# A change to a kernel

A Trainium2 kernel in raw Bass. Each change is traced through the code before it is run; then its result is given, and at the end why.

## The kernel

This version passes the check below. Parts that the changes do not touch are left out, as marked.

~~~python
from contextlib import ExitStack
import concourse.bass as bass
from concourse import mybir
F32 = mybir.dt.float32
BF16 = mybir.dt.bfloat16
I32 = mybir.dt.int32
ALU = mybir.AluOpType
ACT = mybir.ActivationFunctionType
AX_X = mybir.AxisListType.X
P = 128
BIG = 1.0e30
def gnn_layer(nc, x, src, dst, etype, w_q, w_k, w_v, attn_bias, out_w, out_b, gamma, beta, out):
    N, HID = x.shape
    E = src.shape[0]
    R, H, _, D = w_q.shape
    RH = R * H
    TILES = -(-N // P)
    NPAD = TILES * P
    LASTN = N - (TILES - 1) * P
    ROWS = -(-E // P)
    FULL = E // P
    TAIL = E - FULL * P
    B = 4
    STEPS = -(-(ROWS + TILES - 1) // (2 * B)) * 2 * B
    NB = STEPS // B
    NI = NB // 2
# ... lines 27 to 52 stand in the diff
        def sem(name):
# ... lines 54 to 60 stand in the diff
        ident = sb("ident", [P, P])
        ones = sb("ones", [P, P])
        step_id = sb("step_id", [P, ROWT])
# ... lines 64 to 80 left out
        tile_i = sb("tile_i", [1, RROWS], I32)
        crow = sb("crow", [1, RROWS])
        cplus = sb("cplus", [1, RROWS])
# ... lines 84 to 106 stand in the diff
        shl = flat_l[:, 0:2 * ROWT * P].rearrange("p (n k e) -> p n k e", n=2, k=ROWT)
        ints = erow[:].rearrange("p k a e -> p (k a e)")
# ... lines 109 to 112 left out
        fell = sb("fell", [P, 1])
        unsorted_i = sb("unsorted_i", [1, 1], I32)
        oh_lo, oh_lo_t, dst_rep, same, below, above = (flat_a[:, n * P:(n + 1) * P] for n in range(6))
        count, prefix, start, oh_hi, here = (flat_l[:, n * TILES:(n + 1) * TILES] for n in range(5))
# ... lines 117 to 145 stand in the diff
        s = {n: sem(n) for n in (
# ... lines 147 to 158 stand in the diff
        def upto(b):
            return b + CREDIT + 1
# ... lines 161 to 169 stand in the diff
            sp.dma_start(chk[0:CHK_P - 1, CHK_C:CHK_C + 1], dst[CHK_C:E].rearrange("(p c) -> p c", c=CHK_C)[:, 0:1],
                         allow_slow_non_contiguous=True).then_inc(s["s_chk"], 16)
# ... lines 172 to 183 left out
                    sp.sem_inc(s["sp_turn"], 1)
# ... lines 185 to 188 left out
                    sp.sem_inc(s["sp_turn"], 1)
# ... lines 190 to 195 left out
            sp.wait_ge(s["sch"], DLOC_DONE)
            sp.dma_start(dflat[:, 1:ROWT * P * P + 1].rearrange("o (k p e) -> (o p) k e", k=ROWT, e=P), erf[:, 3, :, :]).then_inc(s["s_dfl"], 16)
            sp.dma_start(dflat[:, 0:1], neg5[:, 0:1]).then_inc(s["s_dfl"], 16)
            sp.dma_start(dflat[:, ROWT * P * P + 1:ROWT * P * P + 2], neg5[:, 1:2]).then_inc(s["s_dfl"], 16)
# ... lines 200 to 205 stand in the diff
                done = s["tab_out0"] if j == 0 else s["tab_out1"]
                sp.wait_ge(s["tab_dve"], len(DVE_R) * (t + 1))
                sp.sem_inc(s["sp_turn"], 1)
                sp.wait_ge(s["tab_act"], len(ACT_R) * (t + 1))
                sp.sem_inc(s["sp_turn"], 1)
# ... lines 211 to 218 left out
                    sp.sem_inc(s["sp_turn"], 1)
# ... lines 220 to 223 left out
            for t in range(TILES - 3, TILES):
# ... lines 225 to 230 stand in the diff
            sp.wait_ge(s["s_out"], 32)
        @block.gpsimd
        def _(pool):
# ... lines 234 to 236 left out
            nc.gpsimd.memset(neg5[:], -5.0e5).then_inc(s["s_pad"], 1)
# ... lines 238 to 243 stand in the diff
            nc.gpsimd.affine_select(out=ident[:], in_=ident[:], compare_op=ALU.not_equal, fill=1.0, base=0,
# ... lines 245 to 267 left out
            with pool.Fori(0, NI) as i:
                for j in range(2):
# ... lines 270 to 272 left out
                    done = s["kq0"] if j == 0 else s["kq1"]
# ... lines 274 to 276 left out
            with pool.Fori(0, NB // 4) as i:
                for q in range(4):
                    pool.wait_ge(s["vist_ready"], upto(4 * i + q))
                    pool.sem_inc(s["pool_turn"], 1)
                    for k in range(B):
                        nc.gpsimd.indirect_dma_start(vg[:, q, k, :], None, v_tab,
# ... lines 283 to 289 stand in the diff
                    act.dma_start(kst[:, j, r, HID:KW], attn_bias[r:r + 1, :].broadcast_to((P, H))).then_inc(s["s_bias"], 16)
            for n, w in ((0, w_k), (1, w_v), (2, w_q)):
                for r in range(R):
                    act.dma_start(w_all[:, r, n, :].rearrange("k (h d) -> k h d", h=H), w[r].rearrange("h k d -> k h d")).then_inc(s["s_w"], 16)
# ... lines 294 to 312 left out
            act.wait_ge(s["edges_rdy"], 1)
            def stage_indices(b, j):
                nc.scalar.copy(ist[:, j, 0, :], kidx[:, bass.ds(B * b, B)])
# ... lines 316 to 354 stand in the diff
            for q in range(2):
                stage_value_indices(q, q)
            with act.Fori(0, NB // 4) as i:
                for q in range(4):
                    b = 4 * i + q
                    act.wait_ge(s["wv_ready"], upto(b - 2))
                    act.sem_inc(s["act_turn"], 1)
# ... lines 362 to 368 stand in the diff
                    act.wait_ge(s["o_mm"], t - 1)
                nc.scalar.copy(agt[:, t % 2, :], bank[t % 2][:, 0:P]).then_inc(s["o_cp"], 1)
# ... lines 371 to 374 left out
        def _(pe):
            mm = nc.tensor.matmul
            for name in ("mlt_ready", "fb_ready", "tmax_mm", "c_ohtp", "c_ex", "c_den", "d_ohtp", "d_ex", "v_mm"):
                pe.sem_inc(s[name], CREDIT)
# ... lines 379 to 385 stand in the diff
            pe.wait_ge(s["s_const"], 4)
            pe.wait_ge(s["chk_done"], 2)
            mm(bank[0][0:1, 0:1], fell[0:CHK_P, :], ones[0:CHK_P, 0:1], start=True, stop=True).then_inc(s["fell_ps"], 1)
# ... lines 389 to 392 left out
                    pe.sem_inc(s["pe_turn"], 1)
# ... lines 394 to 400 left out
                    pe.sem_inc(s["pe_turn"], 1)
# ... lines 402 to 405 left out
                    pe.sem_inc(s["pe_turn"], 1)
                    mm(bank[2][:, 0:TILES], oh_lo_t, start, start=True, stop=True).then_inc(s["sort_rk"], 1)
            pe.wait_ge(s["sch"], CPLUS_DONE)
            mm(bank[0][:, 0:RROWS], ones[0:1, :], cplus[:], start=True, stop=True).then_inc(s["sch_ps"], 1)
            pe.wait_ge(s["sch"], ADDR_DONE)
            for n in range(2):
# ... lines 412 to 418 stand in the diff
                    pe.wait_ge(s["sch"], SHIFT_DONE)
                if n >= 2:
                    pe.wait_ge(s["tr_sb"], n - 1)
                for k in range(ROWT):
                    last = nc.tensor.transpose(bank[3 + n % 2][:, k * P:(k + 1) * P], erf[:, n, k, :], ident[:])
# ... lines 424 to 442 left out
            with pe.Fori(1, TILES // 2) as i:
                for j in range(2):
# ... lines 445 to 525 stand in the diff
                pe.sem_inc(s["pe_turn"], 1)
                for k in range(B):
                    last = mm(agg_ps[:, bass.ds(at[k], HID)], oh[:, q, k, :], prod[:, q % 2, k, :],
# ... lines 529 to 545 left out
            for t in range(TILES):
                if t >= 2:
                    pe.wait_ge(s["o_cp"], t - 1)
                nc.tensor.transpose(bank[t % 2][:, 0:P], agg[:, t, :], ident[:]).then_inc(s["o_tr"], 1)
                if t >= 1:
                    project(t - 1)
            project(TILES - 1)
# ... lines 553 to 559 stand in the diff
                    self.sem, self.n, self.base = s[name], 0, base
                def link(self, ins):
                    self.n += 1
                    ins.then_inc(self.sem, 1)
                    dve.wait_ge(self.sem, self.base + self.n)
# ... lines 565 to 628 left out
            sch = Chain("sch")
# ... lines 630 to 638 left out
                V.tensor_scalar(less[:, k, :], bank[0][:, 0:RROWS], step_id[:, k:k + 1], None, ALU.is_lt).then_inc(s["dve_turn"], 1)
# ... lines 640 to 642 left out
            sch.link(V.tensor_copy(row_i[:], row_f[:]))
            assert sch.n == ROWI_DONE
# ... lines 645 to 658 stand in the diff
            sch.link(V.tensor_tensor(erf[:, 0, :, :], erf[:, 0, :, :], esf[:, :, 2, :], ALU.add))
            sch.link(V.tensor_scalar(erf[:, 1, :, :], esf[:, :, 1, :], float(R), None, ALU.mult))
            sch.link(V.tensor_tensor(erf[:, 1, :, :], erf[:, 1, :, :], esf[:, :, 2, :], ALU.add))
            sch.link(V.tensor_copy(erf[:, 2, :, :], esf[:, :, 2, :]))
# ... lines 663 to 676 stand in the diff
            V.tensor_scalar(tpen[:], tmask[:], 1.0, BIG, ALU.subtract, ALU.mult).then_inc(s["edges_rdy"], 1)
            dve.wait_ge(s["s_wot"], 1)
            V.tensor_copy(wo_t[:], bank[7][:, 0:P]).then_inc(s["dve_turn"], 1)
            V.memset(fwd[:, 1, B * P - 1:B * P], -BIG).then_inc(s["dve_turn"], 1)
            V.memset(x_n[:, TILES - 1, :], 0.0).then_inc(s["dve_turn"], 1)
            dve.wait_ge(s["s_bias"], 32 * R)
            def table_tile(t, j, free):
                if free is not None:
                    dve.wait_ge(*free)
                for r in DVE_R:
# ... lines 687 to 689 left out
                    V.tensor_scalar(qst[:, j, r, :], bank[r][:, 2 * HID:3 * HID], SCALE, None, ALU.mult).then_inc(s["tab_dve"], 1)
            for t in range(2):
                table_tile(t, t, None)
            with dve.Fori(1, TILES // 2) as i:
# ... lines 694 to 700 stand in the diff
                last.then_inc(done, 1)
# ... lines 702 to 773 stand in the diff
                dve.wait_ge(s["v_mm"], upto(b - 2))
                dve.wait_ge(s[f"v{slot}"], landed)
# ... lines 776 to 834 left out
~~~

## The check

Each version is built for the chip and then run in the instruction-level simulator with its race detector on. The run must end, and the outputs must be finite and agree with the reference within bounds. A version can fail by a data race, a semaphore race, a deadlock, NaN or inf, wrong values, a read of memory that it has not written, or a refusal by the build. The simulator fills memory that was never written with NaN and refuses most reads of bytes that still belong to an earlier tile. The race detector takes semaphore waits and drains, with what follows from them, as order. Queue order serves between TensorE's matmuls and transposes, except in the row-tile case below; on another engine it does not order a compute instruction's write after an earlier compute instruction's read, whatever the distance. It also counts as data races, when nothing orders them, two engines on one PSUM bank and 32-partition quadrant, reads included; two matmuls from different row tiles of one tiling mode into one bank and quadrant; and two Pool instructions in which different Q7 cores both read or both write the same 16 partitions, the cores being counted from each operand's start partition. A wait on an engine's compute instruction covers its earlier compute instructions. Most reads of SBUF or PSUM bytes last written under another tensor's name are refused, padding included.

## Change 1, to the kernel above

~~~diff
--- before.py
+++ after.py
@@ -27,26 +27,29 @@
     ROWT = -(-STEPS // P)
     RROWS = ROWS + 1
     KW = HID + H
-    PERB = 12
-    TBANKS = -(-TILES // PERB)
+    LAG = 24
+    SPAN = B * (LAG - 2) - (B - 1)
+    WIN = B * RH
     SCALE = 1.0 / (D ** 0.5)
     DVE_R = list(range(0, R, 2))
     ACT_R = list(range(1, R, 2))
     CPLUS_DONE = 3
     ROWI_DONE = CPLUS_DONE + 5
-    ADDR_DONE = ROWI_DONE + 4 + 2 * (TBANKS - 1)
+    ADDR_DONE = ROWI_DONE + 4
     DLOC_DONE = ADDR_DONE + 7
     SHIFT_DONE = DLOC_DONE + 3
     CHK_P = max(p for p in range(1, P + 1) if E % p == 0)
     CHK_C = E // CHK_P
     assert CHK_C + 10 <= ROWT * 3 * P
-    assert HID == P and H * D == P and 0 < TAIL < P and B * P == 512 and PERB * RH <= 512
+    assert HID == P and H * D == P and 0 < TAIL < P and B * P == 512
+    assert LAG % 2 == 0 and SPAN + 1 < STEPS
     rec = nc.dram_tensor("edge_rows", [RROWS, 3 * P], I32).ap()
     srt = nc.dram_tensor("sorted_edge_rows", [ROWS, 3 * P], I32).ap()
     k_tab = nc.dram_tensor("k_table", [NPAD * R, KW], F32).ap()
     v_tab = nc.dram_tensor("v_table", [NPAD * R, HID], F32).ap()
     q_tab = nc.dram_tensor("q_table", [NPAD * R, HID], F32).ap()
     dflat = nc.dram_tensor("local_dst", [1, ROWT * P * P + 2], F32).ap()
+    pen_rows = nc.dram_tensor("run_penalty", [1, ROWT * P * P], F32).ap()
     with ExitStack() as ctx:
         def sb(name, shape, dt=F32):
             return ctx.enter_context(nc.sbuf_tensor(name, shape, dt))
@@ -54,7 +57,8 @@
             return ctx.enter_context(nc.semaphore(name))
         psum = ctx.enter_context(nc.psum_tensor("psum", [P, 8 * 512], F32))
         bank = [psum[:, 512 * n:512 * (n + 1)] for n in range(8)]
-        node_ps = psum[:, 5 * 512:8 * 512]
+        ml_ps, back_ps, win_t = (bank[0], bank[1]), bank[2], bank[3][:, 0:WIN]
+        turn_ps, exp_ps, win_d = (bank[4], bank[5]), bank[6], bank[7][:, 0:WIN]
         agg_ps = psum[:, 0:TILES * HID]
         iota_n = sb("iota_n", [P, P])
         iota_i = sb("iota_i", [P, P], I32)
@@ -84,23 +88,26 @@
         row_f = sb("row_f", [P, ROWT])
         row_i = sb("row_i", [P, ROWT], I32)
         tile_f = sb("tile_f", [P, ROWT])
-        ge1 = sb("ge1", [P, ROWT])
-        ge2 = sb("ge2", [P, ROWT])
         addr2 = sb("addr2", [P, ROWT, 2])
         addr_row = sb("addr_row", [1, 2, ROWT * P], I32)
+        rel_row = sb("rel_row", [1, STEPS], I32)
+        acc_row = sb("acc_row", [1, NB + 1], I32)
+        spans = sb("spans", [1, STEPS - SPAN - 1])
+        long_i = sb("long_i", [1, 2], I32)
+        zeros = sb("zeros", [1, WIN], BF16)
         erow = sb("erow", [P, ROWT, 3, P], I32)
         kidx = sb("kidx", [P, ROWT * P])
         qidx = sb("qidx", [P, ROWT * P])
         ety = sb("ety", [P, ROWT * P])
         dloc = sb("dloc", [P, ROWT * P])
-        pen = sb("pen", [P, ROWT * P])
         islast = sb("islast", [P, ROWT * P])
         tmask = sb("tmask", [P, STEPS, R])
         tpen = sb("tpen", [P, STEPS, R])
         logit = sb("logit", [P, STEPS, H])
         prob = sb("prob", [P, STEPS, H])
-        attn = sb("attn", [P, STEPS, H])
-        flat_l, flat_p, flat_a = (t[:].rearrange("p s h -> p (s h)") for t in (logit, prob, attn))
+        work = sb("work", [P, 2 * B * (KW + HID) + 2 * B * HID + 4 * B * P])
+        flat_l, flat_p = (t[:].rearrange("p s h -> p (s h)") for t in (logit, prob))
+        flat_a = work[:]
         erf = flat_p[:, 0:6 * ROWT * P].rearrange("p (n k e) -> p n k e", n=6, k=ROWT)
         esf = flat_a[:, 0:3 * ROWT * P].rearrange("p (k n e) -> p k n e", k=ROWT, n=3)
         less = flat_a[:, 3 * ROWT * P:3 * ROWT * P + ROWT * RROWS].rearrange("p (k c) -> p k c", k=ROWT)
@@ -117,29 +124,31 @@
         dst_f, lo_f, hi_f, before, rank, spot_f = (flat_l[:, 5 * TILES + n:5 * TILES + n + 1] for n in range(6))
         lo_i, hi_i, rank_i = (ints[:, CHK_C + 7 + n:CHK_C + 8 + n] for n in range(3))
         ist = sb("ist", [P, 2, 2, B], I32)
-        pst = sb("pst", [P, 2, B])
-        ring = sb("ring", [P, 2 * B * (KW + HID)])
+        ring = work[:, 0:2 * B * (KW + HID)]
         kg = ring[:, 0:2 * B * KW].rearrange("p (j b c) -> p j b c", j=2, b=B)
         qg = ring[:, 2 * B * KW:].rearrange("p (j b c) -> p j b c", j=2, b=B)
         vg = ring[:, 0:4 * B * HID].rearrange("p (j b c) -> p j b c", j=4, b=B)
-        prod = sb("prod", [P, 2, B, HID])
+        prod = work[:, 2 * B * (KW + HID):2 * B * (KW + 2 * HID)].rearrange("p (j b c) -> p j b c", j=2, b=B)
         lsum = sb("lsum", [P, 2, B, H])
         ml = sb("ml", [P, 2, B, R, H])
-        oh = sb("oh", [P, 4, B, P])
-        oht = sb("oht", [P, 2, B, P], BF16)
+        oh = work[:, 2 * B * (KW + 2 * HID):].rearrange("p (j b n) -> p j b n", j=4, b=B)
+        oht = sb("oht", [P, 2, B, P])
+        oht_v = sb("oht_v", [P, 2, B, P], BF16)
         pen_s = sb("pen_s", [RH, 2, B * P])
         fwd = sb("fwd", [RH, 2, B * P])
         fe = sb("fe", [P, 2, B, RH])
-        sel = sb("sel", [P, 2, B * R, 3 * H])
+        sel3 = sb("sel3", [P, 2, B * R, 3 * H])
+        sel = sb("sel", [P, 2, B * R, H])
         tsel = sb("tsel", [P, 2, B, H])
         zed = sb("zed", [P, 2, B, H])
         pm = sb("pm", [P, 2, B, R, H])
         att = sb("att", [P, 2, B, H])
-        node_f = sb("node_f", [P, TBANKS * 512])
-        node3 = sb("node3", [P, TBANKS * 512 // H, 3, H], BF16)
+        node_max = sb("node_max", [P, (TILES + B - 1) * RH])
+        node_sum = sb("node_sum", [P, (TILES + B - 1) * RH])
+        node3 = sb("node3", [P, TILES * R, 3, H], BF16)
         agg = logit[:].rearrange("p s h -> p (s h)")[:, 0:TILES * HID].rearrange("p (t c) -> p t c", t=TILES)
         hh = prob[:].rearrange("p s h -> p (s h)")[:, 0:TILES * HID].rearrange("p (t c) -> p t c", t=TILES)
-        sq = attn[:].rearrange("p s h -> p (s h)")[:, 0:TILES * HID].rearrange("p (t c) -> p t c", t=TILES)
+        sq = work[:, 0:TILES * HID].rearrange("p (t c) -> p t c", t=TILES)
         agt = sb("agt", [P, 2, P])
         mu = sb("mu", [P, TILES])
         var = sb("var", [P, TILES])
@@ -147,12 +156,12 @@
             "s_x s_xs0 s_xs1 s_w s_wo s_vecs s_bias s_pad s_ip s_rec s_lastd s_const s_id s_wot "
             "s_chk chk_done fell_ps flag_rdy in_order sort_mask sort_in sort_dve sort_oh sort_zero sort_cnt sort_add sort_base sort_start "
             "sort_t sort_tc sort_rk sort_spot sort_out sort_placed sort_back "
-            "sch sch_ps s_erow s_dfl s_shl addr_ps addr_rdy tr_ps tr_sb edges_rdy zero_rdy "
+            "sch sch_ps s_erow s_dfl s_shl s_prow pen0 pen1 addr_ps addr_rdy tr_ps tr_sb edges_rdy zero_rdy "
             "xt_ps xt_sb tab_mm tab_dve tab_act tab_out0 tab_out1 "
-            "ist_ready pst_ready kq0 kq1 logit_done ml_ready oh_ready mlt_ready pens_ready f_ready fb_ready fe_ready tmax_mm "
-            "nmax_rdy dve_b dve_c dve_d dve_v dve_t "
+            "ist_ready kq0 kq1 logit_done ml_ready oh_ready mlt_ready f_ready fb_ready fe_ready tmax_mm "
+            "long_rdy t_acc d_acc win_zero dve_b dve_c dve_d dve_v dve_t "
             "c_oh c_ohtp c_oht c_ex c_sel c_z c_p c_pm c_den "
-            "nden_rdy zero2 split1 split2 attn_done d_oh d_ohtp d_oht d_ex d_sel "
+            "nden_rdy split d_oh d_ohtp d_oht d_ex d_sel "
             "vist_ready v0 v1 v2 v3 wv_ready v_mm agg_rdy "
             "o_tr o_cp o_mm o_ev fin s_out sq_ask sq_got pool_turn act_turn sp_turn pe_turn dve_turn").split()}
         CREDIT = 4
@@ -161,9 +170,14 @@
         x_full = x[0:(TILES - 1) * P, :].rearrange("(t p) d -> p t d", p=P)
         out_full = out[0:(TILES - 1) * P, :].rearrange("(t p) d -> p t d", p=P)
         block = ctx.enter_context(nc.Block())
-        def addr_of(pe, which, step):
-            return pe.value_load(addr_row[0:1, which, bass.ds(step, 1)], min_val=0,
-                                 max_val=(TILES - 1) * P if which else (TBANKS - 1) * 512 + PERB * RH)
+        def pairs(engine, first, end, batch):
+            with engine.Fori(first // 2, end // 2) as i:
+                for j in range(2):
+                    batch(2 * i + j, j)
+        def short_of(engine):
+            return engine.value_load(long_i[0:1, 1:2], min_val=0, max_val=1)
+        def long_of(engine):
+            return engine.value_load(long_i[0:1, 0:1], min_val=0, max_val=1)
         @block.sync
         def _(sp):
             sp.dma_start(chk[:, 0:CHK_C], dst.rearrange("(p c) -> p c", p=CHK_P)).then_inc(s["s_chk"], 16)
@@ -200,6 +214,8 @@
             sp.wait_ge(s["s_dfl"], 48)
             sp.dma_start(shl[:, 0, :, :], dflat[:, 0:ROWT * P * P].rearrange("o (k p e) -> (o p) k e", k=ROWT, e=P)).then_inc(s["s_shl"], 16)
             sp.dma_start(shl[:, 1, :, :], dflat[:, 2:ROWT * P * P + 2].rearrange("o (k p e) -> (o p) k e", k=ROWT, e=P)).then_inc(s["s_shl"], 16)
+            sp.wait_ge(s["sch"], SHIFT_DONE)
+            sp.dma_start(pen_rows.rearrange("o (k p e) -> (o p) k e", k=ROWT, e=P), erf[:, 5, :, :]).then_inc(s["s_prow"], 16)
             def load_tile(t, j):
                 sp.dma_start(xs[:, j, :], x[bass.ds(t * P, P), :]).then_inc(s["s_xs0"] if j == 0 else s["s_xs1"], 16)
             def store_tile(t, j):
@@ -225,6 +241,16 @@
                 store_tile(t, t % 2)
             sp.dma_start(x_n[:, 0:TILES - 1, :], x_full).then_inc(s["s_x"], 16)
             sp.dma_start(x_n[0:LASTN, TILES - 1, :], x[(TILES - 1) * P:N, :]).then_inc(s["s_x"], 16)
+            def load_penalty(b, j):
+                sp.dma_start(pen_s[:, j, :], pen_rows[:, bass.ds(B * P * b, B * P)].broadcast_to((RH, B * P))).then_inc(s["pen0"] if j == 0 else s["pen1"], 16)
+            sp.wait_ge(s["s_prow"], 16)
+            load_penalty(0, 0)
+            load_penalty(1, 1)
+            with sp.Fori(0, NI - 1) as i:
+                for j in range(2):
+                    sp.wait_ge(s["f_ready"], upto(2 * i + j))
+                    sp.sem_inc(s["sp_turn"], 1)
+                    load_penalty(2 * i + j + 2, j)
             sp.wait_ge(s["fin"], 1)
             sp.dma_start(out_full, sq[:, 0:TILES - 1, :]).then_inc(s["s_out"], 16)
             sp.dma_start(out[(TILES - 1) * P:N, :], sq[0:LASTN, TILES - 1, :]).then_inc(s["s_out"], 16)
@@ -238,6 +264,7 @@
             nc.gpsimd.iota(iota_i[:], [[1, P]], base=0, channel_multiplier=0).then_inc(s["s_const"], 1)
             nc.gpsimd.iota(crow_i[:], [[1, RROWS]], base=0, channel_multiplier=0).then_inc(s["s_const"], 1)
             nc.gpsimd.iota(step_i[:], [[P, ROWT]], base=0, channel_multiplier=1).then_inc(s["s_const"], 1)
+            nc.gpsimd.memset(zeros[:], 0.0)
             nc.gpsimd.memset(ones[:], 1.0).then_inc(s["s_const"], 1)
             nc.gpsimd.memset(ident[:], 0.0).then_inc(s["s_id"], 1)
             pool.wait_ge(s["s_id"], 1)
@@ -283,7 +310,7 @@
                                                      bass.IndirectOffsetOnAxis(ap=ist[:, q // 2, q % 2, k:k + 1], axis=0)).then_inc(s[f"v{q}"], 16)
         @block.scalar
         def _(act):
-            for name in ("ist_ready", "pst_ready", "pens_ready", "fe_ready", "c_oht", "c_p", "d_oht", "vist_ready"):
+            for name in ("ist_ready", "fe_ready", "c_oht", "c_p", "d_oht", "vist_ready"):
                 act.sem_inc(s[name], CREDIT)
             for j in range(2):
                 for r in range(R):
@@ -316,39 +343,48 @@
                 nc.scalar.copy(ist[:, j, 1, :], qidx[:, bass.ds(B * b, B)]).then_inc(s["ist_ready"], 1)
             stage_indices(0, 0)
             stage_indices(1, 1)
-            with act.Fori(0, NI) as i:
-                for j in range(2):
-                    b = 2 * i + j
-                    act.wait_ge(s["logit_done"], upto(b))
-                    act.sem_inc(s["act_turn"], 1)
-                    stage_indices(b + 2, j)
-                    act.wait_ge(s["mlt_ready"], upto(b - 2))
-                    act.sem_inc(s["act_turn"], 1)
-                    nc.scalar.copy(pst[:, j, :], pen[:, bass.ds(B * b, B)]).then_inc(s["pst_ready"], 1)
-                    act.wait_ge(s["mlt_ready"], upto(b))
-                    nc.scalar.copy(pen_s[:, j, :], bank[2 + j][0:RH, :]).then_inc(s["pens_ready"], 1)
-                    act.wait_ge(s["tmax_mm"], upto(b - 2))
-                    act.wait_ge(s["fb_ready"], upto(b))
-                    act.sem_inc(s["act_turn"], 1)
-                    for k in range(B):
-                        last = nc.scalar.activation(fe[:, j, k, :], bank[4][:, (j * B + k) * RH:(j * B + k + 1) * RH], ACT.Copy,
-                                                    scale=islast[:, bass.ds(B * b + k, 1)])
-                    last.then_inc(s["fe_ready"], 1)
-            def one_hot_back(b, j, ready, done, used):
-                act.wait_ge(used, upto(b - 2))
-                act.wait_ge(ready, upto(b))
-                nc.scalar.copy(oht[:, j, :, :].rearrange("p b n -> p (b n)"), bank[j]).then_inc(done, 1)
+            def logits_batch(b, j):
+                act.wait_ge(s["logit_done"], upto(b))
+                act.sem_inc(s["act_turn"], 1)
+                stage_indices(b + 2, j)
+            def last_edges(b, j):
+                act.wait_ge(s["tmax_mm"], upto(b - 2))
+                act.wait_ge(s["fb_ready"], upto(b))
+                act.sem_inc(s["act_turn"], 1)
+                for k in range(B):
+                    last = nc.scalar.activation(fe[:, j, k, :], back_ps[:, (j * B + k) * RH:(j * B + k + 1) * RH], ACT.Copy,
+                                                scale=islast[:, bass.ds(B * b + k, 1)])
+                last.then_inc(s["fe_ready"], 1)
+            def one_hot_back(b, j):
+                act.wait_ge(s["c_ex"], upto(b - 2))
+                act.wait_ge(s["c_ohtp"], upto(b))
+                nc.scalar.copy(oht[:, j, :, :].rearrange("p b n -> p (b n)"), turn_ps[j]).then_inc(s["c_oht"], 1)
             def exponential(b, j):
                 act.wait_ge(s["c_z"], upto(b))
                 act.sem_inc(s["act_turn"], 1)
                 nc.scalar.activation(prob[:, bass.ds(B * b, B), :], zed[:, j, :, :], ACT.Exp).then_inc(s["c_p"], 1)
-            one_hot_back(0, 0, s["c_ohtp"], s["c_oht"], s["c_ex"])
-            with act.Fori(0, NI - 1) as i:
-                for j in range(2):
-                    one_hot_back(2 * i + j + 1, 1 - j, s["c_ohtp"], s["c_oht"], s["c_ex"])
-                    exponential(2 * i + j, j)
-            one_hot_back(NB - 1, 1, s["c_ohtp"], s["c_oht"], s["c_ex"])
-            exponential(NB - 2, 0)
+            def both_batches(b, j):
+                logits_batch(b, j)
+                exponential(b - LAG, j)
+                last_edges(b, j)
+                one_hot_back(b - LAG + 1, 1 - j)
+            def logits_only(b, j):
+                logits_batch(b, j)
+                last_edges(b, j)
+            def softmax_only(b, j):
+                one_hot_back(b + 1, 1 - j)
+                exponential(b, j)
+            pairs(act, 0, LAG, logits_only)
+            act.wait_ge(s["long_rdy"], 1)
+            with act.If(short_of(act) > 0):
+                one_hot_back(0, 0)
+                pairs(act, LAG, NB, both_batches)
+            with act.If(long_of(act) > 0):
+                pairs(act, LAG, NB, logits_only)
+                one_hot_back(0, 0)
+                pairs(act, 0, NB - LAG, softmax_only)
+            pairs(act, NB - LAG, NB - 2, softmax_only)
+            softmax_only(NB - 2, 0)
             exponential(NB - 1, 1)
             def stage_value_indices(b, q):
                 nc.scalar.copy(ist[:, q // 2, q % 2, :], kidx[:, bass.ds(B * b, B)]).then_inc(s["vist_ready"], 1)
@@ -362,7 +398,7 @@
                     stage_value_indices(b + 2, (q + 2) % 4)
                     act.wait_ge(s["d_ex"], upto(b - 2))
                     act.wait_ge(s["d_ohtp"], upto(b))
-                    nc.scalar.copy(oht[:, q % 2, :, :].rearrange("p b n -> p (b n)"), bank[7]).then_inc(s["d_oht"], 1)
+                    nc.scalar.copy(oht_v[:, q % 2, :, :].rearrange("p b n -> p (b n)"), bank[7]).then_inc(s["d_oht"], 1)
             for t in range(TILES):
                 act.wait_ge(s["o_tr"], t + 1)
                 if t >= 2:
@@ -379,7 +415,11 @@
             def addrs_of(which, b):
                 return nc.values_load_multi_w_load_instructions(
                     addr_row[0:1, which, bass.ds(B * b, B)], engines=[mybir.EngineType.PE], min_val=0,
-                    max_val=(TILES - 1) * P if which else TBANKS * 512 - RH, skip_runtime_bounds_check_because="tiles are clamped to TILES - 1 when the schedule is made")[1]
+                    max_val=(TILES - 1) * (P if which else RH), skip_runtime_bounds_check_because="tiles are clamped to TILES - 1 when the schedule is made")[1]
+            def window_addrs_of(b):
+                return nc.values_load_multi_w_load_instructions(
+                    rel_row[0:1, bass.ds(B * b, B)], engines=[mybir.EngineType.PE], min_val=0, max_val=WIN - RH,
+                    skip_runtime_bounds_check_because="a step is at most one node tile on from the step before")[1]
             pe.wait_ge(s["s_id"], 2)
             pe.wait_ge(s["s_wo"], 16)
             nc.tensor.transpose(bank[7][:, 0:P], wo_raw[:], ident[:]).then_inc(s["s_wot"], 1)
@@ -412,7 +452,7 @@
                 for k in range(ROWT):
                     last = mm(bank[1 + n][0:1, k * P:(k + 1) * P], addr2[:, k, n:n + 1], ident[:], start=True, stop=True)
             last.then_inc(s["addr_ps"], 1)
-            for n in range(6):
+            for n in range(5):
                 if n == 0:
                     pe.wait_ge(s["sch"], DLOC_DONE)
                 if n == 4:
@@ -445,81 +485,97 @@
                     table_tile(2 * i + j, j, 16 * i + 16, False)
             table_tile(TILES - 1, 0, 16 * (TILES // 2 + 1), False)
             pe.wait_ge(s["zero_rdy"], 1)
-            with pe.Fori(0, NI) as i:
-                for j in range(2):
-                    b = 2 * i + j
-                    at = addrs_of(0, b)
-                    pe.wait_ge(s["pst_ready"], upto(b))
-                    pe.wait_ge(s["f_ready"], upto(b - 2))
-                    pe.wait_ge(s["ml_ready"], upto(b))
-                    pe.sem_inc(s["pe_turn"], 1)
-                    for k in range(B):
-                        nc.tensor.transpose(bank[j][0:RH, k * P:(k + 1) * P], ml[:, j, k, :, :].rearrange("p r h -> p (r h)"), ident[:])
-                    for k in range(B):
-                        last = nc.tensor.transpose(bank[2 + j][0:RH, k * P:(k + 1) * P], pst[:, j, k:k + 1].broadcast_to((P, RH)), ident[:])
-                    last.then_inc(s["mlt_ready"], 1)
-                    pe.wait_ge(s["fe_ready"], upto(b - 2))
-                    pe.wait_ge(s["f_ready"], upto(b))
-                    pe.sem_inc(s["pe_turn"], 1)
-                    for k in range(B):
-                        last = nc.tensor.transpose(bank[4][:, (j * B + k) * RH:(j * B + k + 1) * RH], fwd[:, j, k * P:(k + 1) * P], ident[0:RH, 0:RH])
-                    last.then_inc(s["fb_ready"], 1)
-                    pe.wait_ge(s["oh_ready"], upto(b))
-                    pe.wait_ge(s["fe_ready"], upto(b))
-                    pe.sem_inc(s["pe_turn"], 1)
-                    for k in range(B):
-                        last = mm(node_ps[:, bass.ds(at[k], RH)], oh[:, j, k, :], fe[:, j, k, :],
-                                  start=False, stop=True, skip_group_check=True)
-                    last.then_inc(s["tmax_mm"], 1)
-            def turn(b, out_bank, j4, made, turned):
-                pe.wait_ge(made, upto(b))
-                for k in range(B):
-                    last = nc.tensor.transpose(out_bank[:, k * P:(k + 1) * P], oh[:, j4, k, :], ident[:])
-                last.then_inc(turned, 1)
-            def expand(b, out_bank, j, back, expanded):
-                at = addrs_of(0, b)
-                pe.wait_ge(back, upto(b))
+            def masked_logits(b, j):
+                pe.wait_ge(s["f_ready"], upto(b - 2))
+                pe.wait_ge(s["ml_ready"], upto(b))
                 pe.sem_inc(s["pe_turn"], 1)
                 for k in range(B):
-                    last = mm(out_bank[:, 3 * k * RH:3 * (k + 1) * RH], oht[:, j, k, :],
-                              node3[:].rearrange("p g n h -> p (g n h)")[:, bass.ds(at[k] * 3, 3 * RH)], start=True, stop=True)
-                last.then_inc(expanded, 1)
-            def add_up(b, j, j4):
-                at = addrs_of(0, b)
+                    last = nc.tensor.transpose(ml_ps[j][0:RH, k * P:(k + 1) * P], ml[:, j, k, :, :].rearrange("p r h -> p (r h)"), ident[:])
+                last.then_inc(s["mlt_ready"], 1)
+            def maxima_back(b, j):
+                pe.wait_ge(s["fe_ready"], upto(b - 2))
+                pe.wait_ge(s["f_ready"], upto(b))
+                pe.sem_inc(s["pe_turn"], 1)
+                for k in range(B):
+                    last = nc.tensor.transpose(back_ps[:, (j * B + k) * RH:(j * B + k + 1) * RH], fwd[:, j, k * P:(k + 1) * P], ident[0:RH, 0:RH])
+                last.then_inc(s["fb_ready"], 1)
+            def to_nodes(window, at, one_hot, values, done):
+                mm(window, zeros[0:1, 0:P], zeros[0:1, :], start=True, stop=True)
+                for k in range(B):
+                    last = mm(window[:, bass.ds(at[k], RH)], one_hot[:, k, :], values[:, k, :],
+                              start=False, stop=True, skip_group_check=True)
+                last.then_inc(done, 1)
+            def maxima_to_nodes(b, j):
+                at = window_addrs_of(b)
+                pe.wait_ge(s["oh_ready"], upto(b))
+                pe.wait_ge(s["t_acc"], upto(b - 1))
+                pe.wait_ge(s["fe_ready"], upto(b))
+                pe.sem_inc(s["pe_turn"], 1)
+                to_nodes(win_t, at, oh[:, j, :, :], fe[:, j, :, :], s["tmax_mm"])
+            def sums_to_nodes(b, j):
+                at = window_addrs_of(b)
+                pe.wait_ge(s["d_acc"], upto(b - 1))
                 pe.wait_ge(s["c_pm"], upto(b))
                 pe.sem_inc(s["pe_turn"], 1)
+                to_nodes(win_d, at, oh[:, 2 + j, :, :], pm[:, j, :, :, :].rearrange("p b r h -> p b (r h)"), s["c_den"])
+            def turn_c(b, j):
+                pe.wait_ge(s["c_oht"], upto(b - 2))
+                pe.wait_ge(s["c_oh"], upto(b))
                 for k in range(B):
-                    last = mm(node_ps[:, bass.ds(at[k], RH)], oh[:, j4, k, :],
-                              pm[:, j, k, :, :].rearrange("p r h -> p (r h)"), start=False, stop=True, skip_group_check=True)
-                last.then_inc(s["c_den"], 1)
-            pe.wait_ge(s["nmax_rdy"], 1)
-            def turn_c(b, q):
-                pe.wait_ge(s["c_oht"], upto(b - 2))
-                turn(b, bank[q % 2], q % 4, s["c_oh"], s["c_ohtp"])
-            def expand_c(b, q):
-                pe.wait_ge(s["c_sel"], upto(b - 2))
-                expand(b, bank[2 + q % 2], q % 2, s["c_oht"], s["c_ex"])
-            turn_c(0, 0)
-            expand_c(0, 0)
-            turn_c(1, 1)
-            expand_c(1, 1)
-            with pe.Fori(0, NB // 4 - 1) as i:
-                for q in range(4):
-                    b = 4 * i + q + 1
-                    turn_c(b + 1, q + 2)
-                    add_up(b - 1, q % 2, q)
-                    expand_c(b + 1, q + 2)
-            for b in range(NB - 3, NB - 1):
-                turn_c(b + 1, b + 1)
-                add_up(b - 1, (b - 1) % 2, (b - 1) % 4)
-                expand_c(b + 1, b + 1)
-            add_up(NB - 2, 0, 2)
-            add_up(NB - 1, 1, 3)
+                    last = nc.tensor.transpose(turn_ps[j][:, k * P:(k + 1) * P], oh[:, 2 + j, k, :], ident[:])
+                last.then_inc(s["c_ohtp"], 1)
+            def expand_c(b, j, maxima):
+                at = addrs_of(0, b)
+                pe.wait_ge(s["c_sel"], upto(b - 1))
+                pe.wait_ge(s["c_oht"], upto(b))
+                pe.wait_ge(s["t_acc"], upto(maxima))
+                pe.sem_inc(s["pe_turn"], 1)
+                for k in range(B):
+                    last = mm(exp_ps[:, k * RH:(k + 1) * RH], oht[:, j, k, :], node_max[:, bass.ds(at[k], RH)], start=True, stop=True)
+                last.then_inc(s["c_ex"], 1)
+            def both_batches(b, j):
+                masked_logits(b, j)
+                maxima_back(b, j)
+                sums_to_nodes(b - LAG, j)
+                maxima_to_nodes(b, j)
+                turn_c(b - LAG + 1, 1 - j)
+                expand_c(b - LAG + 1, 1 - j, b - 1)
+            def logits_only(b, j):
+                masked_logits(b, j)
+                maxima_back(b, j)
+                maxima_to_nodes(b, j)
+            def softmax_only(b, j):
+                turn_c(b + 1, 1 - j)
+                expand_c(b + 1, 1 - j, NB - 1)
+                sums_to_nodes(b, j)
+            pairs(pe, 0, LAG, logits_only)
+            pe.wait_ge(s["long_rdy"], 1)
+            with pe.If(short_of(pe) > 0):
+                turn_c(0, 0)
+                expand_c(0, 0, LAG - 2)
+                pairs(pe, LAG, NB, both_batches)
+            with pe.If(long_of(pe) > 0):
+                pairs(pe, LAG, NB, logits_only)
+                turn_c(0, 0)
+                expand_c(0, 0, NB - 1)
+                pairs(pe, 0, NB - LAG, softmax_only)
+            pairs(pe, NB - LAG, NB - 2, softmax_only)
+            softmax_only(NB - 2, 0)
+            sums_to_nodes(NB - 1, 1)
             pe.wait_ge(s["nden_rdy"], 1)
             def turn_and_expand_d(b, q):
                 pe.wait_ge(s["d_sel"], upto(b - 1))
-                turn(b, bank[7], q, s["d_oh"], s["d_ohtp"])
-                expand(b, bank[7], q % 2, s["d_oht"], s["d_ex"])
+                pe.wait_ge(s["d_oh"], upto(b))
+                for k in range(B):
+                    last = nc.tensor.transpose(bank[7][:, k * P:(k + 1) * P], oh[:, q, k, :], ident[:])
+                last.then_inc(s["d_ohtp"], 1)
+                at = addrs_of(0, b)
+                pe.wait_ge(s["d_oht"], upto(b))
+                pe.sem_inc(s["pe_turn"], 1)
+                for k in range(B):
+                    last = mm(bank[7][:, 3 * k * RH:3 * (k + 1) * RH], oht_v[:, q % 2, k, :],
+                              node3[:].rearrange("p g n h -> p (g n h)")[:, bass.ds(at[k] * 3, 3 * RH)], start=True, stop=True)
+                last.then_inc(s["d_ex"], 1)
             def aggregate(b, q):
                 at = addrs_of(1, b)
                 pe.wait_ge(s["wv_ready"], upto(b))
@@ -553,7 +609,7 @@
         @block.vector
         def _(dve):
             V = nc.vector
-            for name in ("logit_done", "ml_ready", "oh_ready", "f_ready", "c_oh", "c_sel", "c_z", "c_pm", "d_oh", "d_sel", "wv_ready"):
+            for name in ("logit_done", "ml_ready", "oh_ready", "f_ready", "t_acc", "d_acc", "c_oh", "c_sel", "c_z", "c_pm", "d_oh", "d_sel", "wv_ready"):
                 dve.sem_inc(s[name], CREDIT)
             class Chain:
                 def __init__(self, name, base=0):
@@ -645,14 +701,22 @@
             sch.link(V.tensor_tensor(tile_f[:], step_id[:], row_f[:], ALU.subtract))
             sch.link(V.tensor_scalar(tile_f[:], tile_f[:], float(TILES - 1), None, ALU.min))
             sch.link(V.tensor_scalar(addr2[:, :, 0], tile_f[:], float(RH), None, ALU.mult))
-            for m in range(1, TBANKS):
-                sch.link(V.tensor_scalar(ge1[:], tile_f[:], float(PERB * m), float(512 - PERB * RH), ALU.is_ge, ALU.mult))
-                sch.link(V.tensor_tensor(addr2[:, :, 0], addr2[:, :, 0], ge1[:], ALU.add))
             sch.link(V.tensor_scalar(addr2[:, :, 1], tile_f[:], float(P), None, ALU.mult))
             assert sch.n == ADDR_DONE
             dve.wait_ge(s["addr_ps"], 1)
             V.tensor_copy(addr_row[:, 0, :], bank[1][0:1, :]).then_inc(s["addr_rdy"], 1)
             V.tensor_copy(addr_row[:, 1, :], bank[2][0:1, :]).then_inc(s["addr_rdy"], 1)
+            dve.wait_ge(s["addr_rdy"], 2)
+            by_batch = addr_row[:, 0, 0:STEPS].rearrange("o (b k) -> o b k", k=B)
+            V.tensor_tensor(rel_row[:].rearrange("o (b k) -> o b k", k=B), by_batch, by_batch[:, :, 0:1].broadcast_to((1, NB, B)), ALU.subtract).then_inc(s["addr_rdy"], 1)
+            V.memset(acc_row[:, 0:1], 0).then_inc(s["addr_rdy"], 1)
+            V.tensor_copy(acc_row[:, 1:NB + 1], by_batch[:, :, 0]).then_inc(s["addr_rdy"], 1)
+            V.tensor_tensor(spans[:], addr_row[:, 0, 0:STEPS - SPAN - 1], addr_row[:, 0, SPAN + 1:STEPS], ALU.is_equal).then_inc(s["addr_rdy"], 1)
+            dve.wait_ge(s["addr_rdy"], 6)
+            V.tensor_reduce(fell[0:1, :], spans[:], AX_X, ALU.max).then_inc(s["addr_rdy"], 1)
+            dve.wait_ge(s["addr_rdy"], 7)
+            V.tensor_copy(long_i[:, 0:1], fell[0:1, :])
+            V.tensor_scalar(long_i[:, 1:2], fell[0:1, :], 0.0, None, ALU.is_equal).then_inc(s["long_rdy"], 1)
             dve.wait_ge(s["s_erow"], 16 * ROWT)
             sch.link(V.tensor_copy(esf[:], erow[:]))
             sch.link(V.tensor_scalar(erf[:, 0, :, :], esf[:, :, 0, :], float(R), None, ALU.mult))
@@ -663,14 +727,14 @@
             sch.link(V.tensor_tensor(erf[:, 3, :, :], esf[:, :, 1, :], addr2[:, :, 1:2].broadcast_to((P, ROWT, P)), ALU.subtract))
             assert sch.n == DLOC_DONE
             dve.wait_ge(s["s_shl"], 32)
-            sch.link(V.tensor_tensor(erf[:, 4, :, :], erf[:, 3, :, :], shl[:, 0, :, :], ALU.not_equal))
-            sch.link(V.tensor_scalar(erf[:, 4, :, :], erf[:, 4, :, :], -BIG, None, ALU.mult))
-            sch.link(V.tensor_tensor(erf[:, 5, :, :], erf[:, 3, :, :], shl[:, 1, :, :], ALU.not_equal))
+            sch.link(V.tensor_tensor(erf[:, 4, :, :], erf[:, 3, :, :], shl[:, 1, :, :], ALU.not_equal))
+            sch.link(V.tensor_tensor(erf[:, 5, :, :], erf[:, 3, :, :], shl[:, 0, :, :], ALU.not_equal))
+            sch.link(V.tensor_scalar(erf[:, 5, :, :], erf[:, 5, :, :], -BIG, None, ALU.mult))
             assert sch.n == SHIFT_DONE
-            for n, t in enumerate((kidx, qidx, ety, dloc, pen, islast)):
+            for n, t in enumerate((kidx, qidx, ety, dloc, islast)):
                 dve.wait_ge(s["tr_ps"], n + 1)
                 V.tensor_copy(t[:], bank[3 + n % 2]).then_inc(s["tr_sb"], 1)
-            dve.wait_ge(s["tr_sb"], 6)
+            dve.wait_ge(s["tr_sb"], 5)
             for r in range(R):
                 V.tensor_scalar(tmask[:, :, r], ety[:, 0:STEPS], float(r), None, ALU.is_equal).then_inc(s["dve_turn"], 1)
             dve.wait_ge(s["dve_turn"], ROWT + R)
@@ -694,7 +758,13 @@
                 for j in range(2):
                     table_tile(2 * i + j, j, (s["tab_out0"] if j == 0 else s["tab_out1"], 48 * i))
             table_tile(TILES - 1, 0, (s["tab_out0"], 48 * (TILES // 2)))
-            V.memset(node_ps, 0.0).then_inc(s["zero_rdy"], 1)
+            V.memset(node_max[:], 0.0).then_inc(s["win_zero"], 1)
+            V.memset(node_sum[:], 0.0).then_inc(s["win_zero"], 1)
+            V.memset(win_d, 0.0).then_inc(s["win_zero"], 1)
+            dve.wait_ge(s["tab_act"], len(ACT_R) * TILES)
+            V.memset(win_t, 0.0).then_inc(s["zero_rdy"], 1)
+            dve.wait_ge(s["win_zero"], 3)
+            dve.wait_ge(s["zero_rdy"], 1)
             def one_hots(b, slot, done):
                 for k in range(B):
                     last = V.tensor_scalar(oh[:, slot, k, :], iota_n[:], dloc[:, bass.ds(B * b + k, 1)], None, ALU.is_equal)
@@ -702,72 +772,102 @@
             def per_type(t, b):
                 return t[:, bass.ds(B * b, B), :].unsqueeze(3).broadcast_to((P, B, R, H))
             PER_B = 3
-            with dve.Fori(0, NI) as i:
-                for j in range(2):
-                    b = 2 * i + j
-                    c = Chain("dve_b", PER_B * b)
-                    dve.wait_ge(s["kq0"] if j == 0 else s["kq1"], 32 * B * i + 32 * B)
-                    c.link(V.tensor_tensor(prod[:, j, :, :], kg[:, j, :, 0:HID], qg[:, j, :, :], ALU.mult))
-                    c.link(V.tensor_reduce(lsum[:, j, :, :], prod[:, j, :, :].rearrange("p b (h d) -> p b h d", h=H), AX_X, ALU.add))
-                    V.tensor_tensor(logit[:, bass.ds(B * b, B), :], lsum[:, j, :, :], kg[:, j, :, HID:KW], ALU.add).then_inc(s["logit_done"], 1)
-                    dve.wait_ge(s["tmax_mm"], upto(b - 2))
-                    dve.wait_ge(s["logit_done"], upto(b))
-                    c.link(V.tensor_tensor(ml[:, j, :, :, :], logit[:, bass.ds(B * b, B), :].unsqueeze(2).broadcast_to((P, B, R, H)),
-                                           per_type(tmask, b), ALU.mult))
-                    V.tensor_tensor(ml[:, j, :, :, :], ml[:, j, :, :, :], per_type(tpen, b), ALU.add).then_inc(s["ml_ready"], 1)
-                    one_hots(b, j, s["oh_ready"])
-                    dve.wait_ge(s["f_ready"], upto(b - 1))
-                    dve.wait_ge(s["mlt_ready"], upto(b))
-                    dve.wait_ge(s["pens_ready"], upto(b))
-                    V.tensor_tensor_scan(fwd[:, j, :], pen_s[:, j, :], bank[j][0:RH, :], fwd[:, 1 - j, B * P - 1:B * P],
-                                         ALU.add, ALU.max).then_inc(s["f_ready"], 1)
-                    assert c.n == PER_B
-            def split_nodes(tag):
-                c = Chain(tag)
-                f = node_f[:].rearrange("p (g h) -> p g h", h=H)
-                c.link(V.tensor_copy(node_f[:], node_ps))
-                c.link(V.tensor_copy(node3[:, :, 0, :], f))
-                c.link(V.tensor_tensor(f, f, node3[:, :, 0, :], ALU.subtract))
-                c.link(V.tensor_copy(node3[:, :, 1, :], f))
-                c.link(V.tensor_tensor(f, f, node3[:, :, 1, :], ALU.subtract))
-                c.link(V.tensor_copy(node3[:, :, 2, :], f))
-            def pick_type(c, b, j, src_bank, expanded, taken):
+            def logits_batch(b, j):
+                c = Chain("dve_b", PER_B * b)
+                dve.wait_ge(s["kq0"] if j == 0 else s["kq1"], 16 * B * (b - j) + 32 * B)
+                c.link(V.tensor_tensor(prod[:, j, :, :], kg[:, j, :, 0:HID], qg[:, j, :, :], ALU.mult))
+                c.link(V.tensor_reduce(lsum[:, j, :, :], prod[:, j, :, :].rearrange("p b (h d) -> p b h d", h=H), AX_X, ALU.add))
+                V.tensor_tensor(logit[:, bass.ds(B * b, B), :], lsum[:, j, :, :], kg[:, j, :, HID:KW], ALU.add).then_inc(s["logit_done"], 1)
+                dve.wait_ge(s["tmax_mm"], upto(b - 2))
+                dve.wait_ge(s["logit_done"], upto(b))
+                c.link(V.tensor_tensor(ml[:, j, :, :, :], logit[:, bass.ds(B * b, B), :].unsqueeze(2).broadcast_to((P, B, R, H)),
+                                       per_type(tmask, b), ALU.mult))
+                V.tensor_tensor(ml[:, j, :, :, :], ml[:, j, :, :, :], per_type(tpen, b), ALU.add).then_inc(s["ml_ready"], 1)
+                one_hots(b, j, s["oh_ready"])
+                assert c.n == PER_B
+            def scan(b, j):
+                dve.wait_ge(s["f_ready"], upto(b - 1))
+                dve.wait_ge(s["fb_ready"], upto(b - 2))
+                dve.wait_ge(s["pen0"] if j == 0 else s["pen1"], 8 * (b - j) + 16)
+                dve.wait_ge(s["mlt_ready"], upto(b))
+                V.tensor_tensor_scan(fwd[:, j, :], pen_s[:, j, :], ml_ps[j][0:RH, :], fwd[:, 1 - j, B * P - 1:B * P],
+                                     ALU.add, ALU.max).then_inc(s["f_ready"], 1)
+            def take_window(b, nodes, window, summed, taken):
+                at = dve.value_load(acc_row[0:1, bass.ds(b, 1)], min_val=0, max_val=(TILES - 1) * RH)
+                dve.wait_ge(taken, upto(b - 2))
+                dve.sem_inc(s["dve_turn"], 1)
+                dve.wait_ge(summed, upto(b - 1))
+                dve.sem_inc(s["dve_turn"], 1)
+                V.tensor_tensor(nodes[:, bass.ds(at, WIN)], nodes[:, bass.ds(at, WIN)], window, ALU.add).then_inc(taken, 1)
+            def pick_type(c, b, sel, src_bank, parts, tsel, expanded, taken):
                 dve.wait_ge(expanded, upto(b))
-                c.link(V.tensor_tensor(sel[:, j, :, :], src_bank[:, 0:3 * B * RH].rearrange("p (g n) -> p g n", n=3 * H),
-                                       tmask[:].rearrange("p s r -> p (s r)")[:, bass.ds(B * R * b, B * R)].unsqueeze(2).broadcast_to((P, B * R, 3 * H)),
+                c.link(V.tensor_tensor(sel, src_bank[:, 0:parts * B * RH].rearrange("p (g n) -> p g n", n=parts * H),
+                                       tmask[:].rearrange("p s r -> p (s r)")[:, bass.ds(B * R * b, B * R)].unsqueeze(2).broadcast_to((P, B * R, parts * H)),
                                        ALU.mult))
                 dve.sem_inc(taken, 1)
-                c.link(V.tensor_reduce(tsel[:, j, :, :], sel[:, j, :, :].rearrange("p (b r) (n h) -> p b h (r n)", b=B, h=H), AX_X, ALU.add))
-            dve.wait_ge(s["tmax_mm"], upto(NB - 1))
-            split_nodes("split1")
-            V.memset(node_ps, 0.0).then_inc(s["nmax_rdy"], 1)
+                c.link(V.tensor_reduce(tsel, sel.rearrange("p (b r) (n h) -> p b h (r n)", b=B, h=H), AX_X, ALU.add))
             PER_C = 3
-            def softmax_batch(b, j, slot, ahead):
+            def shifted_logits(b, j):
                 c = Chain("dve_c", PER_C * b)
-                pick_type(c, b, j, bank[2 + j], s["c_ex"], s["c_sel"])
+                pick_type(c, b, sel[:, j, :, :], exp_ps, 1, tsel[:, j, :, :], s["c_ex"], s["c_sel"])
                 c.link(V.tensor_tensor(zed[:, j, :, :], logit[:, bass.ds(B * b, B), :], tsel[:, j, :, :], ALU.subtract))
                 V.tensor_scalar(zed[:, j, :, :], zed[:, j, :, :], 0.0, None, ALU.min).then_inc(s["c_z"], 1)
+                assert c.n == PER_C
+            def exponentials_by_type(b, j):
                 dve.wait_ge(s["c_den"], upto(b - 2))
-                if ahead:
-                    one_hots(b + 2, (slot + 2) % 4, s["c_oh"])
                 dve.wait_ge(s["c_p"], upto(b))
                 V.tensor_tensor(pm[:, j, :, :, :], prob[:, bass.ds(B * b, B), :].unsqueeze(2).broadcast_to((P, B, R, H)),
                                 per_type(tmask, b), ALU.mult).then_inc(s["c_pm"], 1)
-                assert c.n == PER_C
-            one_hots(0, 0, s["c_oh"])
-            one_hots(1, 1, s["c_oh"])
-            with dve.Fori(0, NB // 4 - 1) as i:
-                for j4 in range(4):
-                    softmax_batch(4 * i + j4, j4 % 2, j4, True)
-            for j4 in range(4):
-                softmax_batch(NB - 4 + j4, j4 % 2, j4, j4 < 2)
-            dve.wait_ge(s["c_den"], upto(NB - 1))
-            split_nodes("split2")
+            def take_max(b):
+                take_window(b, node_max, win_t, s["tmax_mm"], s["t_acc"])
+            def take_sum(b):
+                take_window(b, node_sum, win_d, s["c_den"], s["d_acc"])
+            def both_batches(b, j):
+                logits_batch(b, j)
+                take_max(b)
+                shifted_logits(b - LAG, j)
+                scan(b, j)
+                exponentials_by_type(b - LAG, j)
+                take_sum(b - LAG)
+                one_hots(b - LAG + 1, 3 - j, s["c_oh"])
+            def logits_only(b, j):
+                logits_batch(b, j)
+                take_max(b)
+                scan(b, j)
+            def softmax_only(b, j):
+                shifted_logits(b, j)
+                take_sum(b)
+                one_hots(b + 1, 3 - j, s["c_oh"])
+                exponentials_by_type(b, j)
+            pairs(dve, 0, LAG, logits_only)
+            dve.wait_ge(s["long_rdy"], 1)
+            with dve.If(short_of(dve) > 0):
+                one_hots(0, 2, s["c_oh"])
+                pairs(dve, LAG, NB, both_batches)
+                take_max(NB)
+            with dve.If(long_of(dve) > 0):
+                pairs(dve, LAG, NB, logits_only)
+                take_max(NB)
+                one_hots(0, 2, s["c_oh"])
+                pairs(dve, 0, NB - LAG, softmax_only)
+            pairs(dve, NB - LAG, NB - 2, softmax_only)
+            softmax_only(NB - 2, 0)
+            shifted_logits(NB - 1, 1)
+            take_sum(NB - 1)
+            exponentials_by_type(NB - 1, 1)
+            take_sum(NB)
+            c = Chain("split")
+            sums = node_sum[:, 0:TILES * RH].rearrange("p (g h) -> p g h", h=H)
+            dve.wait_ge(s["d_acc"], upto(NB - 1))
+            for n in range(2):
+                c.link(V.tensor_copy(node3[:, :, n, :], sums))
+                c.link(V.tensor_tensor(sums, sums, node3[:, :, n, :], ALU.subtract))
+            c.link(V.tensor_copy(node3[:, :, 2, :], sums))
             V.memset(psum[:, 0:7 * 512], 0.0).then_inc(s["nden_rdy"], 1)
             PER_D = 5
             def value_batch(b, j, slot, ahead, landed):
                 c = Chain("dve_d", PER_D * b)
-                pick_type(c, b, j, bank[7], s["d_ex"], s["d_sel"])
+                pick_type(c, b, sel3[:, j, :, :], bank[7], 3, tsel[:, j, :, :], s["d_ex"], s["d_sel"])
                 c.link(V.tensor_scalar(tsel[:, j, :, :], tsel[:, j, :, :], 1e-12, None, ALU.add))
                 c.link(V.reciprocal(tsel[:, j, :, :], tsel[:, j, :, :]))
                 c.link(V.tensor_tensor(att[:, j, :, :], prob[:, bass.ds(B * b, B), :], tsel[:, j, :, :], ALU.mult))
~~~

### Trace

1. The diff, in order.
- Constants: LAG=24, SPAN=4·22−3=85, WIN=4·RH; ADDR_DONE loses the bank terms; DRAM `pen_rows`.
- PSUM: `ml_ps` banks 0,1; `back_ps` 2; `win_t` 3; `turn_ps` 4,5; `exp_ps` 6; `win_d` 7.
- SBUF: `rel_row`, `acc_row`, `spans`, `long_i`, `zeros`, `work` (ring, prod, oh), `oht_v`, `sel3`, `node_max`, `node_sum`; `pen`, `pst`, `attn`, `node_f` go.
- Semaphores: in come s_prow, pen0/1, long_rdy, t_acc, d_acc, win_zero, split; out go pst_ready, pens_ready, nmax_rdy.
- SP: penalties by DMA, `load_penalty(b, j)`.
- Pool: a memset of `zeros`.
- ACT: helpers per batch, a short and a long branch.
- PE: windows, `to_nodes`, `expand_c` from `node_max`; branches.
- DVE: rel_row, acc_row, spans, long_i; shifts swapped; five transposes; zeroing; `take_window`; branches; split of the sums.

2. Address counts. ADDR_DONE is ROWI_DONE + 4: two for tile_f, two for addr2 are printed. The two `addr_row` copies bring addr_rdy to 2, the next four to 6, the reduce to 7; the waits are 2, 6, 7. `long_rdy` rises with the last write of `long_i`, behind the copy of the other element, and a wait on it covers that copy. These agree.

3. Is `zeros` ready for PE? Its Pool memset has no increment, but the `ones` memset behind it increments s_const. The printed s_const increments from iota_i to ones are four, and PE has `pe.wait_ge(s["s_const"], 4)`. The wait covers the earlier Pool instruction. Both operands of the clearing matmul are BF16 and WIN columns lie within one bank.

4. Penalties. The scan waits `8 * (b - j) + 16`: b=0 gives 16, b=2 gives 32, b=24 gives 208 = 13 loads into slot 0. Load b+2 waits f_ready upto(b), so the scan has read the slot. SP sends pen_rows after SHIFT_DONE and waits s_prow 16 before reading it back. `shl[:,0]` is the preceding edge (dflat offset 0 under a table stored from 1), so the penalty marks a run's start and `islast` compares with the following edge. That suits a forward scan.

5. `fwd`. scan(b) writes slot j after fb_ready upto(b-2), so PE has read it. It reads slot 1-j after f_ready upto(b-1). Closed.

6. Maxima window. upto(b)=b+5, and t_acc starts at 4. take_max(b) waits tmax_mm upto(b-1), adds batch b-1's window at acc_row[b], and lifts t_acc to b+5. acc_row[0]=0 and acc_row[b+1] is batch b's address, which match. maxima_to_nodes(b) waits only t_acc upto(b-1), that is take_max(b-1). May PE clear `win_t` before take_max(b) has read it? PE also waits fe_ready(b), which follows fb_ready(b), which follows f_ready(b). DVE issues `take_max(b)` and then `scan(b, j)`; the scan's completion covers take_max. With b=0: t_acc≥4 passes on credit, but f_ready≥5 needs scan(0), behind take_max(0). With b=50: t_acc≥54, and scan(50) is behind take_max(50). Closed by that order.

7. Sum window, long path. `softmax_only` on DVE issues shifted_logits(b), take_sum(b), one_hots(b+1), then exponentials_by_type(b). PE's sums_to_nodes(b) waits c_pm upto(b), raised by the last of these, so take_sum(b) is covered. The window holding batch b-1 has been read before batch b clears it. Closed there.

8. Sum window, short path. `both_batches` on DVE issues `exponentials_by_type(b - LAG, j)` and only then `take_sum(b - LAG)`. The order is the reverse of step 7. Is there another edge holding PE back? PE waits:
`pe.wait_ge(s["d_acc"], upto(b - 1))` and `pe.wait_ge(s["c_pm"], upto(b))`.
First trip, b=24, batch 0: d_acc≥4 is met by CREDIT, c_pm≥5 by exponentials_by_type(0). PE then issues `mm(window, zeros[0:1, 0:P], zeros[0:1, :], start=True, ...)` into bank 7. take_sum(0), later on DVE, reads `win_d` in bank 7; its waits are d_acc≥3 and c_den≥4, both met by credit.
PE's waits before this in trip 24 are f_ready(22), ml_ready(24), fe_ready(22), f_ready(24): all end at scan(24), ahead of exponentials_by_type(0). None reaches take_sum(0).
Middle trip, b=50, batch 26: d_acc≥30 comes from take_sum(25); c_pm≥31 does not cover take_sum(26). take_sum(26) needs c_den≥30, which sums_to_nodes(25) gave, so it may read batch 25's window while PE clears it and adds batch 26. Last trip, b=NB-1: same shape.
The pair is a PE write and a DVE read on one PSUM bank and all quadrants, with no order. The Trainium skill's PSUM page names TensorE-write against VectorE-read on one bank × quadrant a collision that the hardware does not arbitrate.

9. Is the short branch run? It runs where no address equals the one 86 steps on. `agg_ps = psum[:, 0:TILES * HID]` lies below bank 7, so TILES ≤ 28, and ROWT·P ≤ 512 gives STEPS ≤ 512. The sizes and draw of the inputs are not printed. A node tile would need over 86 steps of 128 edges for the long branch; with a spread of destinations over some two dozen tiles the mean is around 20 at most. The short branch is likely.

10. Other places on the short path. oh slot 3-j is rewritten by one_hots(b-23) after take_sum(b-24), which waits c_den upto(b-25), its last reader. `pm` is guarded by c_den upto(b-2). expand_c waits c_sel upto(b-1) for the single `exp_ps`, and c_oht for `oht`. The cross-engine cycle is open: ACT's exponential(b-24) needs c_z, from c_ex, which PE gave one trip before; no deadlock is seen.

11. node_max on the short path. expand_c of batch b-23 reads up to step 4b-89; take_max(b) writes from step 4b-4, distance 85. The test looks at distance 86, so only a tile of exactly 86 steps would slip through. This is a remote second fault.

12. SBUF totals cannot be formed, since allocations are left out; `attn` and `pen` are dropped against `work`. The lifetimes inside `work` close for the sort views: they end before edges_rdy, and the gathers follow it.

13. Ranking. The missing edge of step 8 exists on every trip of the short branch, the first at batch 0. It does not depend on timing for a detector that takes waits and drains as order. If the long branch were taken, step 7 closes the same access. Forecast: a data race on bank 7 between `sums_to_nodes` and `take_sum`.

Verdict before the run: it fails with a data race (chance of passing: 9 in 100).

### Result

The version failed with a data race.

~~~text
PsumBankConflict: PSUM bank conflict (core 0): PE WRITE(psum) and the earlier DVE READ(psum) both use PSUM bank 7, partitions 0-31, and nothing orders them: the earlier instruction is DVE instruction #566 and engine PE is only synchronized with DVE instructions through #565.
Prior Instruction I-4336 : DVE TensorTensor out=[dt.float32@node_sum_set:R[DVE_tmp_4339][[1120, 128], [1, 160]]] in=[dt.float32@node_sum_set:R[DVE_tmp_4339][[1120, 128], [1, 160]], dt.float32@psum_set+3584:[[4096, 128], [1, 160]]] op=AluOpType.add  update:S[d_acc]++1
Current Instruction I-1699 :  PE Matmult out=[dt.float32@psum_set+3584:[[4096, 128], [1, 160]]] in=[dt.bfloat16@zeros_set:[[160, 1], [1, 160]], dt.bfloat16@zeros_set:[[160, 1], [1, 128]]] start_tensor_calc=True stop_tensor_calc=True tile_size=(32, 128) tile_position=(0, 0) 
~~~

## Trying a fix

Step 8: PE's clearing write on bank 7 is ordered through DVE #565, but not `take_sum`'s read, #566. `take_sum` must precede `exponentials_by_type`, which feeds `c_pm`. Likewise the split's `d_acc` wait, `upto(NB - 1)`, misses `take_sum(NB)`, increment NB+1 above `CREDIT`; it needs `upto(NB)`.

~~~diff
--- before.py
+++ after.py
@@ -828,6 +828,6 @@
                 shifted_logits(b - LAG, j)
                 scan(b, j)
+                take_sum(b - LAG)
                 exponentials_by_type(b - LAG, j)
-                take_sum(b - LAG)
                 one_hots(b - LAG + 1, 3 - j, s["c_oh"])
             def logits_only(b, j):
@@ -859,5 +859,5 @@
             c = Chain("split")
             sums = node_sum[:, 0:TILES * RH].rearrange("p (g h) -> p g h", h=H)
-            dve.wait_ge(s["d_acc"], upto(NB - 1))
+            dve.wait_ge(s["d_acc"], upto(NB))
             for n in range(2):
                 c.link(V.tensor_copy(node3[:, :, n, :], sums))
~~~

`c_pm` of a batch now covers its `take_sum`, and through `c_den` orders successive updates of `node_sum`. `take_sum(b - LAG)` needs only the sums PE issued one trip earlier, so no cycle appears. NB + 1 calls on top of `CREDIT` reach `upto(NB)` exactly, so the split's wait ends. No space is added. The main risk is another fault, in the value phase or in left-out lines, that the early stop hid. Chance of passing: 77 in 100.

The patched version passed the check.

The run confirms that the patched version passes the check; it was not run on a chip. The swap is a cure: in the short branch the clear now follows the add of the same batch. It gives up an overlap: `exponentials_by_type(b)` now follows `take_sum(b)`, and so batch b-1's `c_den`. The split's wait closes a real gap by count, but no run tested that hunk alone.

## Why change 1 failed

The rule is the check's: PE and DVE on one bank and quadrant need an order. Before the change DVE read `node_ps` only after the last `tmax_mm` or `c_den`, and `nmax_rdy` or `nden_rdy` held PE back.

A chip could be harmed, depending on timing. The Trainium skill's PSUM page says that such a collision is not arbitrated and that colliding readers mostly get wrong data.

The trace in hindsight. The forecast was right, and step 8 decided it.

Step 11 is false: "only a tile of exactly 86 steps would slip through". `expand_c(b - LAG + 1)` waits `c_oht`, which follows `c_oh` from `one_hots(b - LAG + 1)`, issued after `take_max(b)`. That window is therefore already added.

The trace missed one more gap, which no run showed. The split waits `d_acc` upto(NB-1) and then copies `sums`, which `take_sum(NB)` has just written; the patched version waits upto(NB). Successive adds into `node_sum` in the short branch had an order before the swap too: between two of them DVE waits on its own later instructions, the links of `logits_batch`, and such a wait covers the earlier add.

Step 9's branch was a guess, which the runs settle: by step 7 the long branch orders this access, and the swap, which touches the short branch alone, removed the reported conflict. The printed row of 1120 gives TILES = 25. Step 12's lifetimes rested on left-out lines.

To carry over. When an accumulator takes the previous batch's PSUM window, check that the clear of the window waits for the add with the same batch index. Test this in each branch, since another semaphore may cover the add in one issue order and not in the other.
